# Statistics scratch buffer of the layer-norm stage in a pipelined sparse graph-attention kernel

A Trainium2 kernel in raw Bass, reviewed for correctness before it was run.

## The reference

~~~python
import numpy as np
import jax
import jax.numpy as jnp
def _softmax(x, axis=-1):
    return jax.nn.softmax(x, axis=axis)
def _gelu(x):
    return jax.nn.gelu(x, approximate=True)
def _silu(x):
    return jax.nn.silu(x)
def _sigmoid(x):
    return jax.nn.sigmoid(x)
def _layernorm(x, axis=-1, eps=1e-05):
    m = jnp.mean(x, axis=axis, keepdims=True)
    v = jnp.var(x, axis=axis, keepdims=True)
    return (x - m) / jnp.sqrt(v + eps)
def _scatter_add(tgt, idx, src, axis=0):
    return tgt.at[idx].add(src)
def _segment_sum(src, seg, n):
    return jax.ops.segment_sum(src, seg, n)
kernel_name = 'mk_adj_preln_d1_adj_r2_9be7b9'
def setup_inputs(seed: int=0):
    np.random.seed(seed)
    _w = jnp.asarray
    def _rec_inputs():
        import jax
        import jax.numpy as jnp
        _gk = jax.random.key(seed)
        x = -0.0002928 + 1 * jax.random.normal(jax.random.fold_in(_gk, 1), (8192, 256), jnp.float32)
        _a = jax.random.bernoulli(jax.random.fold_in(_gk, 2), 0.000244141, (8192, 8192))
        _a = jnp.logical_or(_a, jnp.swapaxes(_a, -1, -2))
        _a = jnp.logical_or(_a, jnp.eye(8192, dtype=bool))
        adj = _a.astype(jnp.int32)
        return (x, adj)
    x, adj = _rec_inputs()
    def _L0_gnn_setup():
        import jax, jax.numpy as jnp
        import numpy as np
        N = 4096
        IN_F = 256
        OUT_F = 256
        ALPHA = 0.2
        key = jax.random.key(seed)
        k1, k2, k3, k4, k5 = jax.random.split(key, 5)
        inp = jax.random.normal(k1, (N, IN_F), dtype=jnp.float32)
        adj = jax.random.randint(k2, (N, N), 0, 2, dtype=jnp.int32)
        W1 = jax.random.normal(k3, (IN_F, OUT_F), dtype=jnp.float32) * (1.0 / np.sqrt(IN_F))
        b1 = jnp.zeros((OUT_F,), dtype=jnp.float32)
        a = jax.random.normal(k4, (2 * OUT_F,), dtype=jnp.float32) * (1.0 / np.sqrt(2 * OUT_F))
        a1 = a[:OUT_F]
        a2 = a[OUT_F:]
        b2 = jnp.zeros((), dtype=jnp.float32)
        return {'inp': inp, 'adj': adj, 'W1': W1, 'b1': b1, 'a1': a1, 'a2': a2, 'b2': b2}
    _L0_gnn_all = _L0_gnn_setup()
    _L0_gnn_in = {k: v for k, v in _L0_gnn_all.items() if k in ('W1', 'b1', 'a1', 'a2', 'b2')}
    del _L0_gnn_all
    return {'x': x, 'adj': adj, 'L0_gnn_W1': _L0_gnn_in['W1'], 'L0_gnn_b1': _L0_gnn_in['b1'], 'L0_gnn_a1': _L0_gnn_in['a1'], 'L0_gnn_a2': _L0_gnn_in['a2'], 'L0_gnn_b2': _L0_gnn_in['b2']}
def reference(x, adj, L0_gnn_W1, L0_gnn_b1, L0_gnn_a1, L0_gnn_a2, L0_gnn_b2):
    import jax
    import jax.numpy as jnp
    def _L0_gnn_ref(inp, adj, W1, b1, a1, a2, b2):
        import jax, jax.numpy as jnp
        import numpy as np
        N = 4096
        IN_F = 256
        OUT_F = 256
        ALPHA = 0.2
        h = inp @ W1 + b1
        e = jax.nn.leaky_relu((h @ a1)[:, None] + (h @ a2)[None, :] + b2, ALPHA)
        attention = jnp.where(adj > 0, e, jnp.float32(-1000000000000.0))
        attention = jax.nn.softmax(attention, axis=1)
        h_prime = attention @ h
        return jax.nn.elu(h_prime)
    h = jnp.maximum(_layernorm(x, axis=-1), 0.0)
    x = x + _L0_gnn_ref(h, adj, L0_gnn_W1, L0_gnn_b1, L0_gnn_a1, L0_gnn_a2, L0_gnn_b2)
    return x
_drawn_inputs = setup_inputs
def setup_inputs(seed=0):
    import zlib
    import numpy as np
    out = dict(_drawn_inputs(seed))
    spreads = {'L0_gnn_b1': (0.0, 0.1)}
    factors = {'L0_gnn_a1': 2.805}
    for name, (base, spread) in spreads.items():
        noise = np.random.default_rng([zlib.crc32(name.encode()), seed]).standard_normal(out[name].shape)
        drawn = base * np.exp(spread * noise) if base else spread * noise
        out[name] = jnp.asarray(drawn.astype(out[name].dtype))
    for name, factor in factors.items():
        out[name] = (out[name] * factor).astype(out[name].dtype)
    return out
~~~

## The kernel before

This version failed with a data race:

~~~text
RaceCondition: Single-core race (core 0)
WRITE(stats) without proper synchronization with prior op READ(stats) which is DVE instruction #29, but this WRITE is only synchronized with DVE instructions through #28.
Prior Instruction I-2237 : DVE BNStatsAggregate out=[dt.float32@mean_var_set:[[16, 128], [1, 2]]] in=[dt.float32@stats_set:[[24, 128], [1, 6]]] 
Current Instruction I-2242 : DVE BNStats wait:S[x_in1]>=16 out=[dt.float32@stats_set:[[24, 128], [1, 6]]] in=[dt.float32@gathered_set+2580:[[8256, 128], [1, 256]]] 
~~~

~~~python
import numpy as np
import concourse.bass as bass
from concourse import mybir
from contextlib import ExitStack
F32, BF16, I32, I16 = mybir.dt.float32, mybir.dt.bfloat16, mybir.dt.int32, mybir.dt.int16
ALU = mybir.AluOpType
ACT = mybir.ActivationFunctionType
AX = mybir.AxisListType.X
RMAX = bass.bass_isa.ReduceOp.max
P = 128
N, D = 8192, 256
KD = D // P
BITS = 8
PACK_ROWS = P * BITS
PACKS = N // PACK_ROWS
TILES = N // P
TPP = TILES // PACKS
STEP_COLS = N // TPP
SUB = 512
SEGS = 8
SLOTS = P // 2
PAIRS = TPP
GROUP_COLS = 2
WORD = 2 << BITS
EMPTY = (1 << BITS) - 1
LOWEST = 0.5 - EMPTY
S2, ONE = D, D + 1
S1 = D + 1
ROW = D + 1
WIDE = D + 2
ALPHA = 0.2
EPS = 1e-5
MASKED = -1000000000000.0
SPREAD = 60.0
BATCH = 2
BATCHES = TILES // BATCH
BLOCK = 2
BLOCKS = BATCHES // BLOCK
X_RING = 4
STEPS = TILES
RING = 4
LAG = 9
JB = 8
class Order:
    def __init__(self, eng, sem, passed, start=0):
        self.eng, self.sem, self.passed, self.n = eng, sem, passed, start
    def link(self, instruction, apart=False):
        instruction.then_inc(self.sem, 1)
        self.n = self.n + 1
        if apart:
            wait_apart(self.eng, self.sem, self.n, self.passed)
        else:
            self.eng.wait_ge(self.sem, self.n)
def wait_apart(eng, sem, value, passed):
    eng.wait_ge(sem, value)
    eng.sem_inc(passed, 1)
def gat_kernel(nc, x, adj, W1, b1, a1, a2, b2, out):
    ctx = ExitStack()
    with ctx:
        def sb(name, shape, dt=F32):
            return ctx.enter_context(nc.sbuf_tensor(name, shape, dt))
        def sem(name):
            return ctx.enter_context(nc.semaphore(name))
        table = nc.dram_tensor("table", (N, ROW), F32, kind="Internal").ap()
        s1_dram = nc.dram_tensor("s1_dram", (GROUP_COLS, TILES, SLOTS), F32, kind="Internal").ap()
        s2_dram = nc.dram_tensor("s2_dram", (TILES, P), F32, kind="Internal").ap()
        adj_sb = sb("adj_sb", [P, 4, BITS, SUB], I32)
        signs = sb("signs", [P, 2, BITS, SUB], BF16)
        gathered = sb("gathered", [P, RING, PAIRS, WIDE])
        s1_half = sb("s1_half", [P, TILES, SLOTS])
        column = sb("column", [P, N], I16)
        key = sb("key", [P, 2, STEP_COLS])
        weights = sb("weights", [P, 2, PAIRS, P])
        row_bit = sb("row_bit", [P, 2, PAIRS, BITS], I32)
        bit_mask = sb("bit_mask", [P, BITS], I32)
        top8 = sb("top8", [P, 2, SEGS, 8])
        winners = sb("winners", [P, TPP, SEGS * 8])
        slots = sb("slots", [P, SLOTS])
        slots_twice = sb("slots_twice", [P, 2, SLOTS])
        words = sb("words", [P, PACKS, SLOTS], I32)
        words_less = sb("words_less", [P, SLOTS], I32)
        index = sb("index", [P, PACKS, SLOTS], I32)
        index_now = sb("index_now", [P, RING, PAIRS], I32)
        logits = sb("logits", [P, 2, PAIRS * BITS])
        bound = sb("bound", [P, 2, PAIRS * BITS])
        exps = sb("exps", [P, 2, PAIRS * BITS])
        relu_out = sb("relu_out", [P, 2, D])
        exp_out = sb("exp_out", [P, 2, D])
        x_again = sb("x_again", [P, 2, D])
        result = sb("result", [P, 2, D])
        recip = sb("recip", [P, 2])
        density = sb("density", [P, TILES])
        full = sb("full", [P, 2, PACKS])
        normed = sb("normed", [P, BLOCK, BATCH, D])
        acts_t = sb("acts_t", [P, 2, KD, BATCH * P])
        stats = sb("stats", [P, BLOCK * BATCH, 6])
        mean_var = sb("mean_var", [P, 2, BLOCK * BATCH, 2])
        std = sb("std", [P, 2, BLOCK * BATCH])
        rstd = sb("rstd", [P, 2, BLOCK * BATCH])
        w_ext = sb("w_ext", [P, KD + 1, WIDE])
        a_rows = sb("a_rows", [P, 2, D])
        b2_col = sb("b2_col", [P, 1])
        product = sb("product", [P, KD + 1, D])
        s_rows = sb("s_rows", [TILES, P])
        s_cols = sb("s_cols", [P, TILES, 2])
        ident = sb("ident", [P, P])
        ident_bf = sb("ident_bf", [P, P], BF16)
        scaled = sb("scaled", [P, BITS, P], BF16)
        eps_col = sb("eps_col", [P, 1])
        below = sb("below", [P, 1])
        zero_col = sb("zero_col", [P, 1])
        extremes = sb("extremes", [P, 2])
        bounds = sb("bounds", [P, 2])
        checks = sb("checks", [P, 8])
        flag_f = sb("flag_f", [P, 1])
        flag = sb("flag", [P, 1], I32)
        ps = ctx.enter_context(nc.psum_tensor("ps", [P, 8, SUB], F32))
        sums = [ps[:, 2 * q:2 * q + 2, :].rearrange("p k c -> p (k c)") for q in range(2)]
        slots_ps = ps[:, 6, 0:P]
        out_ps = [ps[:, 4 + q, 0:WIDE] for q in range(2)]
        h_ps = ps[:, 4:4 + BATCH, 0:WIDE]
        turned = ps[:, 6:8, :]
        s1_turned = ps[0:TILES, 7, 0:P]
        adj_in = [sem(f"adj_in{i}") for i in range(4)]
        signs_done = sem("signs_done")
        packs_done = sem("packs_done")
        sums_read = sem("sums_read")
        winners_kept = sem("winners_kept")
        slots_ready = sem("slots_ready")
        slots_turned = sem("slots_turned")
        index_ready = sem("index_ready")
        index_copied = sem("index_copied")
        rows_in = [sem(f"rows_in{i}") for i in range(RING)]
        logits_ready = sem("logits_ready")
        exps_ready = sem("exps_ready")
        weights_ready = sem("weights_ready")
        pv_done = sem("pv_done")
        recip_ready = sem("recip_ready")
        acts_done = sem("acts_done")
        x_again_in = [sem(f"x_again_in{i}") for i in range(2)]
        result_ready = sem("result_ready")
        out_stored = [sem(f"out_stored{i}") for i in range(2)]
        key_order = sem("key_order")
        top8_order = sem("top8_order")
        pack_order = sem("pack_order")
        logits_order = sem("logits_order")
        bits_order = sem("bits_order")
        finish_order = sem("finish_order")
        x_in_sem = [sem(f"x_in{i}") for i in range(X_RING)]
        params_in = sem("params_in")
        ident_ready = sem("ident_ready")
        pool_consts = sem("pool_consts")
        scaled_ready = sem("scaled_ready")
        setup_order = sem("setup_order")
        stats_order = sem("stats_order")
        rstd_order = sem("rstd_order")
        rows_order = sem("rows_order")
        var_ready = sem("var_ready")
        std_ready = sem("std_ready")
        normed_ready = sem("normed_ready")
        s1_turned_ready = sem("s1_turned_ready")
        s1_rows_ready = sem("s1_rows_ready")
        s1_stored = sem("s1_stored")
        s1_in = sem("s1_in")
        turned_ready = sem("turned_ready")
        acts_t_ready = sem("acts_t_ready")
        h_ready = sem("h_ready")
        h_read = sem("h_read")
        table_stored = [sem(f"table_stored{i}") for i in range(RING)]
        extremes_ready = sem("extremes_ready")
        bounds_ready = sem("bounds_ready")
        attend_ready = sem("attend_ready")
        checks_ready = sem("checks_ready")
        checks_done = sem("checks_done")
        flag_ready = sem("flag_ready")
        passed = sem("passed")
        g_turn = sem("g_turn")
        g_s2 = sem("g_s2")
        g_s2_stored = sem("g_s2_stored")
        g_s2_in = sem("g_s2_in")
        g_order = sem("g_order")
        g_row_in = sem("g_row_in")
        g_scores = sem("g_scores")
        g_exps = sem("g_exps")
        g_h_in = sem("g_h_in")
        g_block = sem("g_block")
        g_block_ps = sem("g_block_ps")
        g_block_t = sem("g_block_t")
        g_part = sem("g_part")
        g_added = sem("g_added")
        g_low = sem("g_low")
        g_exp_out = sem("g_exp_out")
        g_result = sem("g_result")
        g_stored = sem("g_stored")
        bias_ext = w_ext[:, KD, :]
        adj_v = adj.rearrange("(b g t) (o s c) -> b o s g t c", g=P, t=BITS, s=2, c=SUB)
        x_block = x.rearrange("(m i p) f -> m p i f", i=BLOCK * BATCH, p=P)
        table_batch = table.rearrange("(m i p) f -> m p i f", i=BATCH, p=P)
        x_tile = x.rearrange("(k p) f -> k p f", p=P)
        out_tile = out.rearrange("(k p) f -> k p f", p=P)
        h_sb = [gathered[:, q, 0:BATCH, :] for q in range(RING)]
        x_in = [gathered[:, q, BATCH:BATCH + BLOCK * BATCH, 0:D] for q in range(X_RING)]
        flat = adj_sb[:, :, :, :].rearrange("p a t c -> p (a t c)")
        g_row, g_rowf = flat[:, 0:N], flat[:, 0:N].bitcast(F32)
        g_e = flat[:, N:2 * N].bitcast(F32)
        g_s2b = gathered[:, :, :, :].rearrange("p a t c -> p (a t c)")[:, 0:N]
        g_h = s1_half[:, :, :].rearrange("p t c -> p (t c)")[:, 0:JB * D].rearrange("p (j f) -> p j f", j=JB)
        g_blk, g_blk_t = weights[:, 0, 0, :], weights[:, 0, 1, :]
        g_acc = weights[:, 1, 0:2, :].rearrange("p a c -> p (a c)")
        table_jb = table.rearrange("(b j p) f -> b p j f", j=JB, p=P)
        block = ctx.enter_context(nc.Block())
        def general_loads(sp):
            sp.wait_ge(g_s2, 1)
            sp.dma_start(s2_dram, s_rows[:, :]).then_inc(g_s2_stored, 16)
            sp.wait_ge(g_s2_stored, 16)
            sp.dma_start(g_s2b, s2_dram.rearrange("(o i) p -> o (i p)", o=1).broadcast_to([P, N])).then_inc(g_s2_in, 16)
            with sp.Fori(0, TILES) as i:
                wait_apart(sp, g_scores, i + 1, passed)
                wait_apart(sp, g_stored, 16 * i + 16, passed)
                sp.dma_start(g_row, adj.rearrange("(i p) n -> i p n", p=P)[i]).then_inc(g_row_in, 16)
                sp.dma_start(x_again[:, 0, :], x_tile[i]).then_inc(g_row_in, 16)
                with sp.Fori(0, TILES // JB) as jb:
                    wait_apart(sp, g_part, i * TILES + jb * JB + 1, passed)
                    sp.dma_start(g_h, table_jb[jb][:, :, 0:D]).then_inc(g_h_in, 16)
                wait_apart(sp, g_result, i + 1, passed)
                sp.dma_start(out_tile[i], result[:, 0, :]).then_inc(g_stored, 16)
            wait_apart(sp, g_stored, 16 * TILES + 16, passed)
        def general_scalar(act):
            with act.Fori(0, TILES) as i:
                act.wait_ge(g_scores, i + 2)
                nc.scalar.activation(g_e, g_e, ACT.Exp, bias=checks[:, 1:2], accum_out=checks[:, 2:3]).then_inc(g_exps, 1)
                act.wait_ge(g_low, i + 1)
                nc.scalar.activation(exp_out[:, 0, :], exp_out[:, 0, :], ACT.Exp, bias=zero_col[:, :]).then_inc(g_exp_out, 1)
        def general_tensor(pe):
            nc.tensor.transpose(ps[0:TILES, 0, 0:P], s_cols[:, :, 0], ident[:, :]).then_inc(g_turn, 1)
            with pe.Fori(0, TILES) as i:
                with pe.Fori(0, TILES // JB) as jb:
                    for jj in range(JB):
                        u = i * TILES + jb * JB + jj
                        pe.wait_ge(g_block, u + 1)
                        nc.tensor.transpose(ps[:, 1, 0:P], g_blk, ident[:, :]).then_inc(g_block_ps, 1)
                        pe.wait_ge(g_block_t, u + 1)
                        pe.wait_ge(g_h_in, 16 * (i * (TILES // JB) + jb + 1))
                        nc.tensor.matmul(ps[:, 2, 0:D], g_blk_t, g_h[:, jj, :], start=True, stop=True).then_inc(g_part, 1)
        def general_vector(dve):
            dve.sem_inc(g_scores, 1)
            dve.sem_inc(g_stored, 16)
            dve.sem_inc(g_part, 1)
            dve.wait_ge(g_turn, 1)
            nc.vector.tensor_copy(s_rows[:, :], ps[0:TILES, 0, 0:P]).then_inc(g_s2, 1)
            dve.wait_ge(g_s2_in, 16)
            with dve.Fori(0, TILES) as i:
                order = Order(dve, g_order, passed, i * GENERAL_LINKS)
                dve.wait_ge(g_row_in, 32 * i + 32)
                dve.wait_ge(g_part, i * TILES + 1)
                order.link(nc.vector.tensor_copy(checks[:, 0:1], s_cols[:, bass.ds(i, 1), 1]))
                order.link(nc.vector.tensor_scalar(g_e, g_s2b, checks[:, 0:1], None, ALU.add))
                order.link(nc.vector.scalar_tensor_tensor(g_e, g_e, ALPHA, g_e, ALU.mult, ALU.max))
                order.link(nc.vector.scalar_tensor_tensor(g_e, g_row, 0.0, g_e, ALU.is_gt, ALU.mult))
                order.link(nc.vector.tensor_scalar(g_rowf, g_row, 0.0, MASKED, ALU.is_le, ALU.mult))
                order.link(nc.vector.tensor_tensor(g_e, g_e, g_rowf, ALU.add))
                order.link(nc.vector.reduce_max(checks[:, 3:4], g_e, AX))
                order.link(nc.vector.memset(g_acc, 0.0))
                nc.vector.tensor_scalar(checks[:, 1:2], checks[:, 3:4], -1.0, None, ALU.mult).then_inc(g_scores, 1)
                wait_apart(dve, g_exps, i + 1, passed)
                order.link(nc.vector.reciprocal(checks[:, 4:5], checks[:, 2:3]), apart=True)
                with dve.Fori(0, TILES // JB) as jb:
                    for jj in range(JB):
                        u = i * TILES + jb * JB + jj
                        nc.vector.tensor_copy(g_blk, g_e[:, bass.ds((jb * JB + jj) * P, P)]).then_inc(g_block, 1)
                        dve.wait_ge(g_block_ps, u + 1)
                        nc.vector.tensor_copy(g_blk_t, ps[:, 1, 0:P]).then_inc(g_block_t, 1)
                        dve.wait_ge(g_part, u + 2)
                        nc.vector.tensor_tensor(g_acc, g_acc, ps[:, 2, 0:D], ALU.add).then_inc(g_added, 1)
                        dve.wait_ge(g_added, u + 1)
                dve.wait_ge(g_stored, 16 * i + 16)
                order.link(nc.vector.tensor_scalar(relu_out[:, 0, :], g_acc, checks[:, 4:5], 0.0, ALU.mult, ALU.max))
                nc.vector.tensor_scalar(exp_out[:, 0, :], g_acc, checks[:, 4:5], 0.0, ALU.mult, ALU.min).then_inc(g_low, 1)
                dve.wait_ge(g_exp_out, i + 1)
                order.link(nc.vector.scalar_tensor_tensor(exp_out[:, 0, :], exp_out[:, 0, :], -1.0, relu_out[:, 0, :],
                                                          ALU.add, ALU.add))
                nc.vector.tensor_tensor(result[:, 0, :], exp_out[:, 0, :], x_again[:, 0, :], ALU.add).then_inc(g_result, 1)
        def is_first_pack(b):
            return isinstance(b, int) and b == 0
        def real(tile, b):
            return not is_first_pack(b) and (not isinstance(tile, int) or 0 <= tile < TILES)
        def all_steps(eng, step, pack_end):
            def body(k, b, o):
                for i in range(RING):
                    step(k + i, b, o + i, i)
            for b in range(2):
                for g in range(TPP // RING):
                    body(b * TPP + g * RING, b, g * RING)
                pack_end(b)
            with eng.Fori(2, PACKS) as b:
                with eng.Fori(0, TPP // RING) as g:
                    body(b * TPP + g * RING, b, g * RING)
                pack_end(b)
            with eng.Fori(0, TPP // RING) as g:
                body(g * RING + STEPS, None, 0)
            body(STEPS + TPP, None, 0)
        def ring_value(t, i, per_use, ring=RING, uses=1):
            return (t - i) * (per_use // ring) + uses * per_use
        @block.sync
        def _(sp):
            sp.dma_start(w_ext[:, 0:KD, 0:D], W1.rearrange("(k p) f -> p k f", p=P)).then_inc(params_in, 16)
            sp.dma_start(a_rows[:, 0, :], a1.rearrange("(o f) -> o f", o=1).broadcast_to([P, D])).then_inc(params_in, 16)
            sp.dma_start(a_rows[:, 1, :], a2.rearrange("(o f) -> o f", o=1).broadcast_to([P, D])).then_inc(params_in, 16)
            sp.dma_start(w_ext[:, KD, 0:D], b1.rearrange("(o f) -> o f", o=1).broadcast_to([P, D])).then_inc(params_in, 16)
            sp.dma_start(b2_col[:, :], b2.broadcast_to([P, 1])).then_inc(params_in, 16)
            with sp.Fori(0, PACKS) as b:
                with sp.Fori(0, TPP // 2) as j:
                    for p in range(2):
                        for s in range(2):
                            i = 2 * p + s
                            wait_apart(sp, signs_done, b * 16 + 4 * j + i + 1, passed)
                            sp.dma_start(adj_sb[:, i, :, :], adj_v[b, 2 * j + p, s]).then_inc(adj_in[i], 16)
            sp.wait_ge(flag_ready, 1)
            needed = sp.value_load(flag[0:1, 0:1], min_val=0, max_val=1)
            with sp.If(needed != 0):
                general_loads(sp)
            sp.nop()
        @block.gpsimd
        def _(pool):
            pool.memset(ident[:, :], 0.0).then_inc(ident_ready, 1)
            pool.wait_ge(ident_ready, 1)
            pool.affine_select(out=ident[:, :], in_=ident[:, :], compare_op=ALU.not_equal, fill=1.0, base=0,
                               pattern=[[-1, P]], channel_multiplier=1).then_inc(ident_ready, 1)
            pool.iota(column[:, :], pattern=[[1, N]], base=0, channel_multiplier=0).then_inc(pool_consts, 1)
            pool.memset(weights[:, :, :, :], 0.0).then_inc(pool_consts, 1)
            pool.memset(gathered[:, :, BATCH + BLOCK * BATCH:, 0:D], 0.0)
            pool.memset(gathered[:, :, BATCH:, S2:S2 + 1], 0.0)
            pool.memset(gathered[:, :, BATCH:, ONE:ONE + 1], 1.0).then_inc(pool_consts, 1)
            with pool.Fori(0, BATCHES // RING) as m:
                for q in range(RING):
                    wait_apart(pool, h_read, RING * m + q + 1, passed)
                    pool.dma_start(table_batch[RING * m + q], h_sb[q][:, :, 0:ROW]).then_inc(table_stored[q], 16)
            pool.wait_ge(extremes_ready, 1)
            pool.partition_all_reduce(bounds[:, :], extremes[:, :], P, RMAX).then_inc(bounds_ready, 1)
            pool.wait_ge(s1_rows_ready, 1)
            for g in range(GROUP_COLS):
                pool.dma_start(s1_dram[g].rearrange("t (i b) -> t i b", b=BITS),
                               s_rows[:, :].rearrange("t (i g b) -> t i g b", g=GROUP_COLS, b=BITS)[:, :, g, :])\
                    .then_inc(s1_stored, 16)
            pool.wait_ge(s1_stored, 32)
            for g in range(GROUP_COLS):
                pool.dma_start(s1_half[g * SLOTS:(g + 1) * SLOTS, :, :].rearrange("p t c -> p (t c)"),
                               s1_dram[g].rearrange("(o t) c -> o (t c)", o=1).broadcast_to([SLOTS, TILES * SLOTS]))\
                    .then_inc(s1_in, 16)
            for q in range(RING):
                pool.wait_ge(table_stored[q], 16 * (BATCHES // RING))
            pool.wait_ge(attend_ready, 1)
            with pool.Fori(0, PACKS) as b:
                wait_apart(pool, index_ready, b + 1, passed)
                with pool.Fori(0, TPP // RING) as g:
                    for i in range(RING):
                        t = b * TPP + g * RING + i
                        pool.wait_ge(pv_done, t + 1)
                        pool.tensor_copy(index_now[:, i, :], index[:, b, bass.ds((g * RING + i) * PAIRS, PAIRS)])\
                            .then_inc(index_copied, 1)
                        wait_apart(pool, index_copied, t + 1, passed)
                        for q in range(PAIRS):
                            pool.indirect_dma_start(
                                out=gathered[:, i, q, 0:ROW], out_offset=None, in_=table,
                                in_offset=bass.IndirectOffsetOnAxis(ap=index_now[:, i, q:q + 1], axis=0),
                                bounds_check=N - 1, oob_is_err=False).then_inc(rows_in[i], 16)
            pool.wait_ge(checks_ready, 1)
            pool.partition_all_reduce(flag_f[:, :], checks[:, 0:1], P, RMAX).then_inc(checks_done, 1)
            pool.wait_ge(checks_done, 1)
            pool.tensor_copy(flag[:, :], flag_f[:, :]).then_inc(flag_ready, 1)
        @block.scalar
        def _(act):
            act.sem_inc(acts_done, 2)
            act.sem_inc(signs_done, 4)
            def load_x(m):
                if m >= X_RING:
                    act.wait_ge(normed_ready, (m - X_RING + 1) * BLOCK)
                act.dma_start(x_in[m % X_RING], x_block[m]).then_inc(x_in_sem[m % X_RING], 16)
            def take_signs(k, p, s):
                i = 2 * p + s
                act.wait_ge(adj_in[i], ring_value(k, p, 16, 2))
                act.wait_ge(packs_done, 2 * k + s + 1)
                nc.scalar.activation(signs[:, s, :, :], adj_sb[:, i, :, :], ACT.Sign,
                                     bias=below[:, :]).then_inc(signs_done, 1)
            def rectify(u):
                q = u % 2
                act.wait_ge(turned_ready, u + 1)
                if u >= 2:
                    act.wait_ge(h_ready, u - 1)
                nc.scalar.activation(acts_t[:, q, :, :].rearrange("p k c -> p (k c)"), turned[:, q, :], ACT.Relu)\
                    .then_inc(acts_t_ready, 1)
            def deviations(m):
                act.wait_ge(var_ready, m + 1)
                nc.scalar.activation(std[:, m % 2, :], mean_var[:, m % 2, :, 1], ACT.Sqrt, bias=eps_col[:, :])\
                    .then_inc(std_ready, 1)
            def half_step(m):
                if m + X_RING < BLOCKS:
                    load_x(m + X_RING)
                for n in range(BLOCK):
                    rectify(m * BLOCK + n)
                if m + 3 < BLOCKS:
                    deviations(m + 3)
            def step(k, b, o, i):
                p = i % 2
                if b is not None:
                    take_signs(k, p, 0)
                if is_first_pack(b):
                    half_step(2 * k)
                t, q = k - (LAG + 1), (i - (LAG + 1)) % 2
                if real(t, b):
                    exponents(t, q)
                if b is not None:
                    take_signs(k, p, 1)
                if is_first_pack(b):
                    half_step(2 * k + 1)
                t, q = k - (LAG + 2), (i - (LAG + 2)) % 2
                if real(t, b):
                    fetch_x(t, q)
                    normalise(t, q)
                t, q = k - (LAG + 3), (i - (LAG + 3)) % 2
                if real(t, b):
                    store(t, q)
            def fetch_x(t, q):
                act.wait_ge(result_ready, t + 1)
                act.dma_start(x_again[:, q, :], x_tile[t]).then_inc(x_again_in[q], 16)
            def exponents(t, q):
                act.wait_ge(logits_ready, t + 1)
                nc.scalar.activation(exps[:, q, :], logits[:, q, :], ACT.Exp, bias=zero_col[:, :]).then_inc(exps_ready, 1)
            def normalise(t, q):
                act.wait_ge(recip_ready, t + 1)
                nc.scalar.activation(relu_out[:, q, :], out_ps[q][:, 0:D], ACT.Relu, scale=recip[:, q:q + 1])
                nc.scalar.activation(exp_out[:, q, :], out_ps[q][:, 0:D], ACT.Exp, bias=zero_col[:, :],
                                     scale=recip[:, q:q + 1]).then_inc(acts_done, 1)
            def store(t, q):
                act.wait_ge(result_ready, t + 3)
                act.dma_start(out_tile[t], result[:, q, :]).then_inc(out_stored[q], 16)
            for m in range(X_RING):
                load_x(m)
            for m in range(3):
                deviations(m)
            all_steps(act, step, lambda b: None)
            for p in range(2):
                act.wait_ge(out_stored[p], 16 * (TILES // 2) + 16)
            act.wait_ge(flag_ready, 1)
            needed = act.value_load(flag[0:1, 0:1], min_val=0, max_val=1)
            with act.If(needed != 0):
                general_scalar(act)
            act.nop()
        @block.tensor
        def _(pe):
            pe.sem_inc(packs_done, 2)
            pe.sem_inc(pv_done, RING)
            pe.wait_ge(ident_ready, 2)
            pe.wait_ge(scaled_ready, BITS)
            def turn(u):
                q = u % 2
                pe.wait_ge(normed_ready, u + 1)
                if u >= 2:
                    pe.wait_ge(acts_t_ready, u - 1)
                for k in range(KD):
                    for i in range(BATCH):
                        last = nc.tensor.transpose(turned[:, q, (k * BATCH + i) * P:(k * BATCH + i + 1) * P],
                                                   normed[:, u % BLOCK, i, k * P:(k + 1) * P], ident[:, :])
                last.then_inc(turned_ready, 1)
            def project(u):
                q = u % 2
                pe.wait_ge(acts_t_ready, u + 1)
                if u >= 1:
                    pe.wait_ge(h_read, u)
                for i in range(BATCH):
                    for k in range(KD):
                        last = nc.tensor.matmul(h_ps[:, i, :], acts_t[:, q, k, i * P:(i + 1) * P], w_ext[:, k, :],
                                                start=(k == 0), stop=(k == KD - 1))
                last.then_inc(h_ready, 1)
            def half_step(m):
                for n in range(BLOCK):
                    project(m * BLOCK + n)
                    if m + 1 < BLOCKS:
                        turn((m + 1) * BLOCK + n)
            def add_signs(k, p, s):
                if s == 0:
                    pe.wait_ge(sums_read, k + 1)
                pe.wait_ge(signs_done, 2 * k + s + 5)
                for t in range(BITS):
                    last = nc.tensor.matmul(sums[p][:, s * SUB:(s + 1) * SUB], scaled[:, t, :], signs[:, s, t, :],
                                            start=(t == 0), stop=(t == BITS - 1))
                last.then_inc(packs_done, 1)
            def turn_slots(b):
                pe.wait_ge(slots_ready, b + 1)
                nc.tensor.transpose(slots_ps, slots_twice[:, :, :].rearrange("p a c -> p (a c)"), ident[:, :])\
                    .then_inc(slots_turned, 1)
            def weigh(t, q, ring):
                pe.wait_ge(weights_ready, 2 * t + 2)
                pe.wait_ge(acts_done, t + 1)
                for i in range(PAIRS):
                    last = nc.tensor.matmul(out_ps[q], weights[:, q, i, :], gathered[:, ring, i, :],
                                            start=(i == 0), stop=(i == PAIRS - 1))
                last.then_inc(pv_done, 1)
            def step(k, b, o, i):
                for s in range(2):
                    if b is not None:
                        add_signs(k, i % 2, s)
                    if is_first_pack(b):
                        half_step(2 * k + s)
                t = k - (LAG + 1)
                if real(t, b):
                    weigh(t, (i - (LAG + 1)) % 2, (i - (LAG + 1)) % RING)
            def pack_end(b):
                if is_first_pack(b):
                    pe.wait_ge(h_read, BATCHES)
                    nc.tensor.transpose(s1_turned, s_cols[:, :, 1], ident[:, :]).then_inc(s1_turned_ready, 1)
                turn_slots(b)
            for u in range(BLOCK):
                turn(u)
            all_steps(pe, step, pack_end)
            pe.wait_ge(flag_ready, 1)
            needed = pe.value_load(flag[0:1, 0:1], min_val=0, max_val=1)
            with pe.If(needed != 0):
                general_tensor(pe)
            pe.nop()
        @block.vector
        def _(dve):
            for q in range(2):
                dve.sem_inc(out_stored[q], 16)
            dve.sem_inc(sums_read, 2)
            dve.sem_inc(result_ready, 2)
            nc.vector.memset(eps_col[:, :], EPS)
            nc.vector.memset(below[:, :], -0.5)
            nc.vector.memset(zero_col[:, :], 0.0)
            for t in range(BITS):
                nc.vector.memset(bit_mask[:, t:t + 1], 2 << t)
            dve.wait_ge(ident_ready, 2)
            for t in range(BITS):
                nc.vector.tensor_scalar(scaled[:, t, :], ident[:, :], float(1 << t), None, ALU.mult)\
                    .then_inc(scaled_ready, 1)
            dve.wait_ge(params_in, 80)
            setup = Order(dve, setup_order, passed)
            for c, a in ((S2, 1), (S1, 0)):
                setup.link(nc.vector.tensor_tensor(
                    product[:, :, :], w_ext[:, :, 0:D],
                    a_rows[:, a, :].rearrange("p (o f) -> p o f", o=1).broadcast_to([P, KD + 1, D]), ALU.mult))
                setup.link(nc.vector.reduce_sum(w_ext[:, :, c], product[:, :, :], AX))
            setup.link(nc.vector.tensor_tensor(bias_ext[:, S1:S1 + 1], bias_ext[:, S1:S1 + 1], b2_col[:, :], ALU.add))
            def take_stats(m):
                dve.wait_ge(x_in_sem[m % X_RING], 16 * (m // X_RING) + 16)
                for i in range(BLOCK * BATCH):
                    last = nc.vector.bn_stats(stats[:, i, :], x_in[m % X_RING][:, i, :])
                last.then_inc(stats_order, 1)
                wait_apart(dve, stats_order, m + 1, passed)
                for i in range(BLOCK * BATCH):
                    last = nc.vector.bn_aggr(mean_var[:, m % 2, i, :], stats[:, i, :])
                last.then_inc(var_ready, 1)
            def norm(m):
                dve.wait_ge(std_ready, m + 1)
                nc.vector.reciprocal(rstd[:, m % 2, :], std[:, m % 2, :]).then_inc(rstd_order, 1)
                dve.wait_ge(rstd_order, m + 1)
                for n in range(BLOCK):
                    if m > 0:
                        dve.wait_ge(turned_ready, (m - 1) * BLOCK + n + 1)
                    for i in range(BATCH):
                        j = n * BATCH + i
                        last = nc.vector.tensor_scalar(normed[:, n, i, :], x_in[m % X_RING][:, j, :],
                                                       mean_var[:, m % 2, j, 0:1], rstd[:, m % 2, j:j + 1],
                                                       ALU.subtract, ALU.mult)
                    last.then_inc(normed_ready, 1)
            def take_rows(u):
                ring = u % RING
                dve.wait_ge(h_ready, u + 1)
                if u >= RING:
                    dve.wait_ge(table_stored[ring], 16 * (u // RING))
                nc.vector.tensor_tensor(
                    h_sb[ring], h_ps, bias_ext.rearrange("p (o f) -> p o f", o=1).broadcast_to([P, BATCH, WIDE]),
                    ALU.add).then_inc(rows_order, 1)
                dve.wait_ge(rows_order, u + 1)
                nc.vector.tensor_copy(s_cols[:, u * BATCH:(u + 1) * BATCH, :], h_sb[ring][:, :, S2:S2 + 2]).then_inc(h_read, 1)
            def half_step(m):
                take_rows(m * BLOCK)
                if m + 3 < BLOCKS:
                    take_stats(m + 3)
                take_rows(m * BLOCK + 1)
                if m + 2 < BLOCKS:
                    norm(m + 2)
            def end_projection():
                dve.wait_ge(h_read, BATCHES)
                setup.link(nc.vector.reduce_max(extremes[:, 0:1], s_cols[:, :, 0], AX))
                setup.link(nc.vector.tensor_reduce(checks[:, 1:2], s_cols[:, :, 0], AX, ALU.min))
                nc.vector.tensor_scalar(extremes[:, 1:2], checks[:, 1:2], -1.0, None, ALU.mult).then_inc(extremes_ready, 1)
                dve.wait_ge(s1_turned_ready, 1)
                nc.vector.tensor_copy(s_rows[:, :], s1_turned).then_inc(s1_rows_ready, 1)
            def begin_tiles():
                for q in range(RING):
                    dve.wait_ge(table_stored[q], 16 * (BATCHES // RING))
                nc.vector.memset(gathered[:, :, 0:BATCH, ONE:ONE + 1], 1.0).then_inc(attend_ready, 1)
                dve.wait_ge(bounds_ready, 1)
                dve.wait_ge(s1_in, 16 * GROUP_COLS)
            def list_step(k, o, p):
                dve.wait_ge(packs_done, 2 * k + 4)
                nc.vector.scalar_tensor_tensor(key[:, p, :], sums[p], LOWEST, column[:, bass.ds(o * STEP_COLS, STEP_COLS)],
                                               ALU.is_gt, ALU.mult).then_inc(key_order, 1)
                dve.wait_ge(key_order, k + 1)
                nc.vector.scalar_tensor_tensor(key[:, p, :], key[:, p, :], float(WORD), sums[p], ALU.mult, ALU.add)\
                    .then_inc(sums_read, 1)
                wait_apart(dve, sums_read, k + 3, passed)
                by_seg = key[:, p, :].rearrange("p (c s) -> p s c", s=SEGS)
                for s in range(SEGS):
                    last = nc.vector.max(top8[:, p, s, :], by_seg[:, s, :])
                last.then_inc(top8_order, 1)
            def keep_winners(k, o, p):
                dve.wait_ge(top8_order, k + 1)
                nc.vector.tensor_copy(winners[:, bass.ds(o, 1), :].rearrange("p o c -> p (o c)"),
                                      top8[:, p, :, :].rearrange("p s c -> p (s c)")).then_inc(winners_kept, 1)
            def list_pack(b):
                order = Order(dve, pack_order, passed, b * PACK_LINKS)
                flat_w = winners[:, :, :].rearrange("p o c -> p (o c)")
                dve.wait_ge(winners_kept, TPP * b + TPP)
                order.link(nc.vector.reduce_max(full[:, 0, bass.ds(b, 1)],
                                                flat_w.rearrange("p (n e) -> p n e", e=8)[:, :, 7], AX), apart=True)
                for r in range(SLOTS // 8):
                    order.link(nc.vector.max(slots[:, 8 * r:8 * r + 8], flat_w), apart=True)
                    if r < SLOTS // 8 - 1:
                        order.link(nc.vector.match_replace(flat_w, slots[:, 8 * r:8 * r + 8], flat_w, -1e6), apart=True)
                nc.vector.tensor_copy(full[:, 1, bass.ds(b, 1)], slots[:, SLOTS - 1:SLOTS])
                nc.vector.tensor_scalar(
                    slots_twice[:, :, :], slots[:, :].rearrange("p (o c) -> p o c", o=1).broadcast_to([P, 2, SLOTS]),
                    float(EMPTY), None, ALU.add).then_inc(slots_ready, 1)
                dve.wait_ge(slots_turned, b + 1)
                for g in range(GROUP_COLS):
                    rows = slice(g * SLOTS, (g + 1) * SLOTS)
                    order.link(nc.vector.tensor_copy(words[rows, b, :],
                                                     slots_ps[rows, :].rearrange("p (n g) -> p n g", g=GROUP_COLS)[:, :, g]))
                order.link(nc.vector.tensor_scalar(words_less[:, :], words[:, b, :], -1.0, None, ALU.add))
                nc.vector.tensor_scalar(index[:, b, :], words_less[:, :], WORD.bit_length() - 1, None,
                                        ALU.logical_shift_right).then_inc(index_ready, 1)
            words_by_tile = words[:, :, :].rearrange("p b (i q) -> p (b i) q", q=PAIRS)
            def make_logits(t, q, ring):
                order = Order(dve, logits_order, passed, t * LOGITS_LINKS)
                lg, bd, s1 = logits[:, q, :], bound[:, q, :], s1_half[:, bass.ds(t, 1), :]
                order.link(nc.vector.tensor_scalar(bd, s1.rearrange("p o c -> p (o c)"), bounds[:, 0:1], None, ALU.add))
                order.link(nc.vector.scalar_tensor_tensor(bd, bd, ALPHA, bd, ALU.mult, ALU.max))
                dve.wait_ge(rows_in[ring], ring_value(t, ring, 16 * PAIRS))
                order.link(nc.vector.tensor_tensor(
                    lg.rearrange("p (i t) -> p i t", t=BITS),
                    s1.rearrange("p o (i t) -> p (o i) t", t=BITS),
                    gathered[:, ring, :, S2:S2 + 1].broadcast_to([P, PAIRS, BITS]), ALU.add))
                order.link(nc.vector.scalar_tensor_tensor(lg, lg, ALPHA, lg, ALU.mult, ALU.max))
                nc.vector.tensor_tensor(lg, lg, bd, ALU.subtract).then_inc(logits_ready, 1)
                nc.vector.tensor_tensor(
                    row_bit[:, q, :, :],
                    words_by_tile[:, bass.ds(t, 1), :].rearrange("p o i -> p (o i)").rearrange("p (i o) -> p i o", o=1)
                    .broadcast_to([P, PAIRS, BITS]),
                    bit_mask[:, :].rearrange("p (o t) -> p o t", o=1).broadcast_to([P, PAIRS, BITS]),
                    ALU.bitwise_and).then_inc(bits_order, 1)
            def make_weights(t, q):
                dve.wait_ge(exps_ready, t + 1)
                dve.wait_ge(bits_order, t + 1)
                dve.wait_ge(pv_done, t + RING - 1)
                for g in range(GROUP_COLS):
                    rows = slice(g * SLOTS, (g + 1) * SLOTS)
                    nc.vector.scalar_tensor_tensor(
                        diagonal(weights[rows, q, :, :].rearrange("p i c -> p (i c)"), g * BITS, P + GROUP_COLS * BITS),
                        row_bit[rows, q, :, :], 0.0,
                        exps[rows, q, :].rearrange("p (i t) -> p i t", t=BITS), ALU.is_gt, ALU.mult)\
                        .then_inc(weights_ready, 1)
            def invert(t, q):
                dve.wait_ge(pv_done, t + RING + 1)
                nc.vector.tensor_copy(density[:, bass.ds(t, 1)], out_ps[q][:, ONE:ONE + 1])
                nc.vector.reciprocal(recip[:, q:q + 1], out_ps[q][:, ONE:ONE + 1]).then_inc(recip_ready, 1)
            def finish(t, q):
                order = Order(dve, finish_order, passed, t * FINISH_LINKS)
                dve.wait_ge(acts_done, t + 3)
                dve.wait_ge(x_again_in[q], ring_value(t, q, 16, 2))
                dve.wait_ge(out_stored[q], ring_value(t, q, 16, 2))
                nc.vector.tensor_scalar(exp_out[:, q, :], exp_out[:, q, :], 1.0, -1.0, ALU.min, ALU.add)
                order.link(nc.vector.tensor_tensor(relu_out[:, q, :], relu_out[:, q, :], x_again[:, q, :], ALU.add))
                nc.vector.tensor_tensor(result[:, q, :], relu_out[:, q, :], exp_out[:, q, :], ALU.add)\
                    .then_inc(result_ready, 1)
            def step(k, b, o, i):
                p, t, q = i % 2, k - LAG, (i - LAG) % 2
                if real(t, b):
                    make_logits(t, q, (i - LAG) % RING)
                if is_first_pack(b):
                    for n in range(2):
                        half_step(2 * k + n)
                if b is not None:
                    list_step(k, o, p)
                if real(t - 1, b):
                    invert(t - 1, 1 - q)
                if real(t, b):
                    make_weights(t, q)
                if real(t - 2, b):
                    finish(t - 2, q)
                if b is not None:
                    keep_winners(k, o, p)
            def pack_end(b):
                if is_first_pack(b):
                    end_projection()
                list_pack(b)
                if is_first_pack(b):
                    begin_tiles()
            take_stats(0)
            take_stats(1)
            norm(0)
            take_stats(2)
            norm(1)
            dve.wait_ge(pool_consts, 3)
            all_steps(dve, step, pack_end)
            after = Order(dve, setup_order, passed, setup.n)
            after.link(nc.vector.reduce_max(checks[:, 2:3], full[:, :, :].rearrange("p a b -> p (a b)"), AX))
            after.link(nc.vector.tensor_scalar(checks[:, 2:3], checks[:, 2:3], LOWEST, None, ALU.is_gt))
            after.link(nc.vector.tensor_reduce(checks[:, 3:4], density[:, :], AX, ALU.min))
            after.link(nc.vector.tensor_scalar(checks[:, 3:4], checks[:, 3:4], 0.0, None, ALU.is_le))
            after.link(nc.vector.tensor_tensor(checks[:, 4:5], bounds[:, 0:1], bounds[:, 1:2], ALU.add))
            after.link(nc.vector.tensor_scalar(checks[:, 4:5], checks[:, 4:5], SPREAD, None, ALU.is_gt))
            after.link(nc.vector.tensor_tensor(checks[:, 5:6], checks[:, 2:3], checks[:, 3:4], ALU.max))
            nc.vector.tensor_tensor(checks[:, 0:1], checks[:, 5:6], checks[:, 4:5], ALU.max).then_inc(checks_ready, 1)
            dve.wait_ge(flag_ready, 1)
            needed = dve.value_load(flag[0:1, 0:1], min_val=0, max_val=1)
            with dve.If(needed != 0):
                general_vector(dve)
            dve.nop()
PACK_LINKS = 1 + (SLOTS // 8) + (SLOTS // 8 - 1) + GROUP_COLS + 1
LOGITS_LINKS = 4
FINISH_LINKS = 1
GENERAL_LINKS = 11
def diagonal(flat, start, step):
    ap = flat[:, start:start + BITS].rearrange("p (o t) -> p o t", o=1)
    dims = [list(d) for d in ap.ap]
    return bass.AP(tensor=ap.tensor, offset=ap.offset, ap=[dims[0], [step, PAIRS], [1, BITS]])
_INS = ["x", "adj", "L0_gnn_W1", "L0_gnn_b1", "L0_gnn_a1", "L0_gnn_a2", "L0_gnn_b2"]
def kernel(**inputs):
    import concourse.bacc as _bacc
    from concourse.bass_utils import run_bass_kernel_spmd as _run
    nc = _bacc.Bacc("TRN2", target_bir_lowering=False, num_devices=1)
    arrays, args = {}, []
    for name in _INS:
        a = np.ascontiguousarray(inputs[name])
        if a.ndim == 0:
            a = a.reshape(1, 1)
        arrays[name] = a
        args.append(nc.dram_tensor(name, a.shape, mybir.dt.from_np(a.dtype), kind="ExternalInput").ap())
    out = nc.dram_tensor("out", (N, D), F32, kind="ExternalOutput").ap()
    gat_kernel(nc, *args, out)
    return _run(nc, [arrays], core_ids=[0]).results[0]["out"]
~~~

## The change

The kernel layer-normalises x in blocks of 512 rows, projects them, and overlaps this with packing the adjacency into neighbour lists; gathering neighbour rows and computing the attention come after the projection. The edit gives the `bn_stats` scratch a second half, selected by `m % 2`. The statistics of one block can then be taken while the previous block's aggregation is still in the Vector pipeline. `mean_var`, `std` and `rstd` already alternate in the same way.

~~~diff
--- before.py
+++ after.py
@@ -92,9 +92,9 @@
         density = sb("density", [P, TILES])
         full = sb("full", [P, 2, PACKS])
         normed = sb("normed", [P, BLOCK, BATCH, D])
         acts_t = sb("acts_t", [P, 2, KD, BATCH * P])
-        stats = sb("stats", [P, BLOCK * BATCH, 6])
+        stats = sb("stats", [P, 2, BLOCK * BATCH, 6])
         mean_var = sb("mean_var", [P, 2, BLOCK * BATCH, 2])
         std = sb("std", [P, 2, BLOCK * BATCH])
         rstd = sb("rstd", [P, 2, BLOCK * BATCH])
         w_ext = sb("w_ext", [P, KD + 1, WIDE])
@@ -543,13 +543,13 @@
             setup.link(nc.vector.tensor_tensor(bias_ext[:, S1:S1 + 1], bias_ext[:, S1:S1 + 1], b2_col[:, :], ALU.add))
             def take_stats(m):
                 dve.wait_ge(x_in_sem[m % X_RING], 16 * (m // X_RING) + 16)
                 for i in range(BLOCK * BATCH):
-                    last = nc.vector.bn_stats(stats[:, i, :], x_in[m % X_RING][:, i, :])
+                    last = nc.vector.bn_stats(stats[:, m % 2, i, :], x_in[m % X_RING][:, i, :])
                 last.then_inc(stats_order, 1)
                 wait_apart(dve, stats_order, m + 1, passed)
                 for i in range(BLOCK * BATCH):
-                    last = nc.vector.bn_aggr(mean_var[:, m % 2, i, :], stats[:, i, :])
+                    last = nc.vector.bn_aggr(mean_var[:, m % 2, i, :], stats[:, m % 2, i, :])
                 last.then_inc(var_ready, 1)
             def norm(m):
                 dve.wait_ge(std_ready, m + 1)
                 nc.vector.reciprocal(rstd[:, m % 2, :], std[:, m % 2, :]).then_inc(rstd_order, 1)
~~~

## The check

The check is the build for the chip, then a run in the instruction-level simulator with its race detector on. The run must end, and the outputs must be finite and agree with the reference within bounds. The ways it can end:

A. it passes
B. a data race: two accesses to the same memory (SBUF, PSUM or DRAM) that nothing orders, a PSUM bank conflict among them
C. a semaphore race: a wait that different increments can meet, or an increment or clear that is not ordered with a wait and can change what the wait sees
D. deadlock or hang: instructions wait on each other for ever, whether the build finds the cycle, the simulator stops, or the run times out
E. NaN or inf turns up in an output or on the way
F. wrong values: finite, but they differ from the reference by more than the check allows
G. a read of memory that was never written or still holds another tile's data, or an access out of bounds
H. the build refuses the kernel: no space, an operand or instruction that the hardware rules do not allow, or a check of the builder such as low-precision accumulation
I. the chip stops the program with an error

## The review, before the run

**`stats`, the changed buffer.** The race report counts same-engine hazards and treats a completed wait on a Vector instruction's increment as covering that instruction and all earlier Vector instructions. Counting DVE instructions gives 11 memsets, 8 `scaled`, 5 setup, `bn_stats` #25–28 and `bn_aggr` #29–32. That matches "#29" and "through #28".
- Block 1 now writes the other half, so it no longer meets #29.
- Block 2 returns to half 0. Before it, `wait_apart(dve, stats_order, m + 1, passed)` of block 1 covers through #36, and `dve.wait_ge(rstd_order, m + 1)` in `norm(0)` covers through #41.
- In general, `bn_stats(m)` follows the `stats_order` wait of m-1, whose signal comes after `bn_aggr(m-2)`. Two halves suffice, and both index expressions were changed.

**`mean_var`, `std`, `rstd`.** `take_stats(m)` rewrites the half read by `norm(m-2)`, which is earlier in program order and covered by the `stats_order` wait. ACT's read of it is covered by `std_ready`, waited in `norm(m-2)`. `deviations(m)` waits `var_ready >= m+1`, signalled after the reciprocal of m-2. Safe.

**`normed`, `x_in`, `turned`, `acts_t`.**
- `norm(m)` waits `turned_ready >= 2(m-1)+n+1`.
- `load_x(m)` waits `normed_ready >= 2(m-3)`.
- `turn(u)` waits `acts_t_ready >= u-1`.
- `rectify(u)` waits `h_ready >= u-1`.

Each names the previous user of the slot. Pool memsets in `gathered` touch rows 6–7 and columns 256–257, disjoint from x_in (rows 2–5, columns 0–255).

**Deadlock in the first pack.** For half step m:
- DVE needs `turned_ready >= 2m+4` for `norm(m+2)`.
- PE reaches `turn(2m+3)` after `project(2m+1)`, which needs `h_read >= 2m+1` from `take_rows(2m)`, already issued.
- ACT's `deviations(m+3)` needs `take_stats(m+3)`, which precedes `take_rows(2m+1)`.

The preamble closes too: `norm(1)` needs turns 0 and 1, which need only `norm(0)`.

**Steady state.** `make_weights(k-9)` in DVE step k needs `exponents` of ACT step k+1. The `take_signs(k+1, 0)` before it needs only `add_signs(k, 0)`. `invert(k-10)` needs PE step k, fed by weights from DVE step k-1. There is no cycle, including at pack ends and in the drain.

**PSUM.** Sums use banks 0–3, `h_ps` then `out_ps` use 4–5, and `turned` then the slot and s1 transposes use 6–7. PE waits `h_read >= 32` before the handover. `sums_read`, `acts_done` and `recip_ready` separate writers and readers per bank, as the PSUM Partial Sum Buffer page of the Trainium skill requires.

**Counts.**
- `PACK_LINKS` = 1+8+7+2+1 = 19, and the code makes 19 links.
- Logits make 4 links and finish makes 1, as declared.
- `rows_in` gains 128 per tile, matching `ring_value`. The next gather into that ring waits `pv_done`.
- `out_stored` ends at 16·32+16, as waited.
- Waits on semaphores shared by several DMAs ask for the full total.

**Space.** The tensors total about 203 KB per partition. The SBUF page of the Trainium skill gives about 208 KiB (212,992 bytes) usable. The edit adds 96 bytes.

**Uninitialised reads and numerics.** Empty slots give index 8388607, which the bounds check skips. The stale rows are finite: x, h, earlier gathers, or zeros from the memset. The stale S2 value is zero or a real s2, so exp stays finite and the zero bit masks it. Keys stay below 2^22, exact in fp32. ELU as relu + min(exp,1) − 1 matches the reference.

**Least trust.** The earlier run stopped at about the 33rd DVE instruction, so this report exercised nothing later. The long hand-synchronised attention part and the overlay of `x_in` and `h_sb` on `gathered` are the weakest ground. The overlay needs the detector to distinguish strided columns exactly. A list overflow past 64 slots, against a mean near 40, would trigger the general path. That is unlikely but possible.

Chances: A 0.77, B 0.10, C 0.02, D 0.03, E 0.01, F 0.04, G 0.01, H 0.01, I 0.01.

Forecast: A.

## The result

The version passed the check.

## Why

**What the earlier run fixes.** The Vector engine issues 11 memsets, 8 writes of `scaled` and 5 setup instructions before the statistics. That puts block 0's four `bn_stats` at #25–28 and its four `bn_aggr` at #29–32. The report names #29 as the unprotected reader, says the new write is "only synchronized with DVE instructions through #28", and shows the write waiting on `x_in1`. So the pair was block 0's first `bn_aggr` against block 1's first `bn_stats`, #33. The `stats_order` wait lies before the aggregations, so it covers block 0's writes of `stats` and none of its reads of `stats`. The report also shows that the detector does not take program order on the Vector engine as enough.

**Why the second half removes it.** `nc.vector.bn_stats(stats[:, m % 2, i, :], ...)` sends block 1 to half 1. Block 2 returns to half 0, last read at #29–32. By then `wait_apart(dve, stats_order, m + 1, passed)` of block 1 covers through #36, and `dve.wait_ge(rstd_order, m + 1)` of `norm(0)` through #41. Block 2's first write is #46. In general the wait inside `take_stats(m-1)` follows an increment issued after `bn_aggr(m-2)`, so two halves suffice.

**Only one pair was bare.** By count, every other neighbouring pair already had a wait between that covers the aggregations. `norm(0)` stands before `take_stats(2)`. In `half_step`, `take_rows(m * BLOCK)` with its `rows_order` wait stands before `take_stats(m + 3)`. Moving `norm(0)` ahead of `take_stats(1)` would not by itself have been enough: `take_stats(1)` and `take_stats(2)` would then stand together with no such wait between (not run).

**Slip in the edit.** Had `bn_aggr` been given `stats[:, 0, i, :]`, odd blocks would have read half 0, the previous block's statistics. Odd blocks would have been normalised with finite but wrong values (not run).

**Neighbours of the buffer.** `bn_aggr(m)` overwrites the half of `mean_var` that `norm(m-2)` read. The `stats_order` wait of block m follows that norm. ACT's read of the half is closed by `dve.wait_ge(std_ready, m + 1)` in `norm(m-2)`. `x_in` is reloaded only after `act.wait_ge(normed_ready, (m - X_RING + 1) * BLOCK)`.

**The part the failing run never reached.** The pass decides for it; these lines carry it:
- `pe.wait_ge(h_read, BATCHES)` hands banks 4 to 7 from the projection to the attention.
- `weigh` waits `acts_done`, and ACT waits `recip_ready`. ACT, DVE and PE thus take turns on each `out_ps` bank.
- Eight gathers of 16 give 128 per tile on `rows_in`. `make_logits` waits for exactly that through `ring_value(t, ring, 16 * PAIRS)`.
- `PACK_LINKS` is 19 and `list_pack` makes 19 links. A wrong constant would have put each later pack's waits off from the real count.

**Not settled.** Nothing shown tells whether `flag` was set, so the `general_*` branches may never have executed. Other seeds and the margin of error are not shown either.

## On a chip

The pass does not show how the chip would behave under its own timing: the order between Vector instructions and the hand-over of PSUM banks rest here on the simulator's detector. The Trainium skill's page "VectorE: DVE Perf Modes" says the drain between Vector instructions does not make a same-engine read after write safe; this kernel puts a semaphore wait between `bn_stats` and `bn_aggr`, but no chip run is shown.

## The review in hindsight

The forecast was right. The deciding step was numbering the Vector instructions until they agreed with the report: "`bn_stats` #25–28 and `bn_aggr` #29–32". That fixed what each wait covers. The review then followed the buffer one trip further, to block 2's return to half 0, and found it covered through #36 and #41. It also checked that "both index expressions were changed", which closes the stale-statistics slip.

It rightly said that the earlier report tells nothing of the later code, and it went through that code by counts and hand-overs. Its space figure of about 203 KB holds when the tensors are added up.

One thing was left unsaid: in the old code only the pair `take_stats(0)`, `take_stats(1)` lacked a wait between that covers the aggregations. Seeing this would have shown how narrow the fault was, and that the calls in `half_step` did not depend on the second half.

## What to carry to other kernels

When a race report names an instruction number, count instructions until the number fits, then write down what each wait covers. A wait placed between producer and consumer protects the producer's writes; it says nothing about the consumer's reads when the buffer is written again. After a buffer is doubled, check the first return to the same half, and check that writer and reader both use the new index. A race report that names one pair does not clear the code after that point, which needs its own check.
